# A change to a kernel

A Trainium2 kernel in raw Bass. Each change is traced through the code before it is run; then its result is given, and at the end why.

## The inputs

From the reference program:

~~~python
kernel_name = 'mk_pixart_seq_d4_seqx_r4_d05e4d'
~~~

The reference program's inputs, by name, type and shape:

~~~text
x: float32 [2, 1024, 256]
ctx_1024: float32 [2, 64, 256]
cond_1024: float32 [2, 256]
L0_xcond_Wq: float32 [256, 256]
L0_xcond_bq: float32 [256]
L0_xcond_Wkv: float32 [256, 512]
L0_xcond_bkv: float32 [512]
L0_xcond_Wp: float32 [256, 256]
L0_xcond_bp: float32 [256]
L0_xcond_Wss_q: float32 [256, 512]
L0_xcond_bss_q: float32 [512]
L0_xcond_Wss_kv: float32 [256, 512]
L0_xcond_bss_kv: float32 [512]
L1_xcond_ln_gamma: float32 [256]
L1_xcond_ln_beta: float32 [256]
L1_xcond_Wq: float32 [256, 256]
L1_xcond_Wk: float32 [256, 256]
L1_xcond_Wv: float32 [256, 256]
L1_xcond_router_W: float32 [768, 3]
L1_xcond_router_b: float32 [3]
L1_xcond_e_w1: float32 [3, 768, 512]
L1_xcond_e_b1: float32 [3, 512]
L1_xcond_e_w2: float32 [3, 512, 256]
L1_xcond_e_b2: float32 [3, 256]
L1_xcond_gate_w1: float32 [768, 256]
L1_xcond_gate_b1: float32 [256]
L1_xcond_gate_w2: float32 [256, 256]
L1_xcond_gate_b2: float32 [256]
L1_xcond_out_w: float32 [256, 256]
L1_xcond_out_b: float32 [256]
L2_xcond_W_mod: float32 [256, 1536]
L2_xcond_b_mod: float32 [1536]
L2_xcond_W_qkv: float32 [256, 768]
L2_xcond_b_qkv: float32 [768]
L2_xcond_W_proj: float32 [256, 256]
L2_xcond_b_proj: float32 [256]
L2_xcond_W_qc: float32 [256, 256]
L2_xcond_b_qc: float32 [256]
L2_xcond_W_kvc: float32 [256, 512]
L2_xcond_b_kvc: float32 [512]
L2_xcond_W_cproj: float32 [256, 256]
L2_xcond_b_cproj: float32 [256]
L2_xcond_W_mlp1: float32 [256, 1024]
L2_xcond_b_mlp1: float32 [1024]
L2_xcond_W_mlp2: float32 [1024, 256]
L2_xcond_b_mlp2: float32 [256]
L3_xcond_w_ada: float32 [256, 2304]
L3_xcond_b_ada: float32 [2304]
L3_xcond_w_qkv: float32 [256, 768]
L3_xcond_b_qkv: float32 [768]
L3_xcond_w_so: float32 [256, 256]
L3_xcond_b_so: float32 [256]
L3_xcond_w_q: float32 [256, 256]
L3_xcond_b_q: float32 [256]
L3_xcond_w_kv: float32 [256, 512]
L3_xcond_b_kv: float32 [512]
L3_xcond_w_co: float32 [256, 256]
L3_xcond_b_co: float32 [256]
L3_xcond_w_m1: float32 [256, 2048]
L3_xcond_b_m1: float32 [2048]
L3_xcond_w_m2: float32 [1024, 256]
L3_xcond_b_m2: float32 [256]
~~~

## The kernel

This version passes the check below. Parts that the changes do not touch are left out, as marked.

~~~python
from contextlib import ExitStack
import numpy as np
import concourse.bass as bass
import concourse.mybir as mybir
F32 = mybir.dt.float32
F32R = mybir.dt.float32r
ALU = mybir.AluOpType
ACT = mybir.ActivationFunctionType
X = mybir.AxisListType.X
P = 128
D = 256
KC = D // P
B = 2
L = 1024
T = L // P
NB = 2
TB = T // NB
BLK = TB * P
# ... lines 19 to 23 left out
E = 3
RH = 512
MC = E * RH // P
HID = 1024
NC_HID = HID // P
# ... lines 29 to 48 left out
N_LN, N_Q, N_RES = 8, 3, 8
NP = H // 2
N_RING = 2 + H * T + NP
N_KEY = 4 * T * NP + NP
KA = 4 * HD
N_SPR = 12 * 16
N_MROW = 4 * 16
UNITS = H * T
LEAD = 22
N_RA = 12 * 16
N_UNIT = T * KC
N_CU = NB * KC
def key_entries(p):
    return 2 * max(0, 2 * T * (p + 1) + 2 - LEAD) + p + 1
def bursts_of(n):
    u = n % (2 * T)
    if n < 4 or u == 4:
        return ()
    return {5: (n - 5,), 6: (n - 5,), 7: (n - 5, n - 4)}.get(u, (n - 4,))
def build(nc, out, g):
    es = ExitStack()
    with es:
        base = (nc.sbuf_base + 63) // 64 * 64
        top = [base]
        def at(name, shape, dt, offset):
            return nc.alloc_sbuf_tensor_at(name, shape, dt, offset=offset)
# ... lines 75 to 83 left out
        def sem(name):
            return es.enter_context(nc.semaphore(name))
# ... lines 86 to 114 left out
        hTlo = at("hTlo", [P, NB, KC, BLK], F32R, top[0])
        hT = keep("hT", [P, NB, KC, BLK])
# ... lines 117 to 130 left out
        RA = region(40 * 1024 + 64)
        RC1 = region(34 * 1024)
        RC2 = region(24 * 1024)
        RF = region(48 * 1024)
        assert top[0] <= nc.sbuf_usable_end, (top[0], nc.sbuf_usable_end)
        K1 = 1024
# ... lines 137 to 152 left out
        (w3a, w3b), e2 = weights(RC2, [("w3a", [P, KC, 2 * HID]), ("w3b", [P, NC_HID, D])])
# ... lines 154 to 192 left out
        pT = at("pT", [E, NB, BLK], F32, RF + 28 * K1)
        p_bc = at("p_bc", [P, NB, E, BLK], F32, RF + 32 * K1)
        rT = [at("rT_0", [P, KC, BLK], F32, RF + 44 * K1), at("rT_1", [P, KC, BLK], F32, RC2 + 20 * K1)]
        w1p = [at("w1hi", [P, E, KC, RH], F32R, RC1), at("w1lo", [P, E, KC, RH], F32R, RA + 4 * K1)]
        w2p = [at("w2hi", [P, MC, D], F32R, RC1 + 12 * K1), at("w2lo", [P, MC, D], F32R, RA + 16 * K1)]
        hs1 = at("hs1", [P, NB, KC, BLK], F32R, RC1 + 24 * K1)
        rtmp = at("rtmp", [P, BLK], F32, RC1 + 32 * K1)
        rhi = [at(f"rhi_{i}", [P, BLK], F32R, o) for i, o in enumerate((RA, RA + 2 * K1, RF + 12 * K1, RF + 14 * K1))]
        rlo = at("rlo", [P, 4, BLK], F32R, RF + 16 * K1)
        qx = at("qx", [P, 4, L], F32R, RA)
        kx = at("kx", [P, 4, L], F32R, RA + 16 * K1)
        dense = [at(n, [P, L], F32R, o) for n, o in (("q_hi", RC2 + 8 * K1), ("q_lo", RA + 32 * K1),
                                                     ("k_hi", RC2), ("k_lo", RC2 + 4 * K1))]
        v2 = at("v2", [P, T, H * VS + HD], F32, RC2 + 12 * K1)
        pt = at("pt", [P, 8, L], F32, RF + 16 * K1)
        full = [hT[:, qk].rearrange("p c q -> p (c q)") for qk in range(2)]
        accS = at("accS", [P, 2, BLK], F32, RF + 8 * K1)
        w1s = at("w1s", [P, 2, KC, HID], F32R, RA)
        w2s = at("w2s", [P, 2, NC_HID, D], F32R, RA + 16 * K1)
        hs = at("hs", [P, NB, 2, KC, BLK], F32R, RF + 24 * K1)
        gelu = at("gelu", [P, 4, BLK], F32, RA + 32 * K1)
# ... lines 214 to 219 stand in the diff
        kT3 = at("kT3", [P, NB, KC, BLK], F32, RA + 16 * K1)
        ps = es.enter_context(nc.psum_tensor("ps", [P, 8, 512], F32))
        consts_ld, ident_ld, rows_ld, ctx_ld = sem("consts_ld"), sem("ident_ld"), sem("rows_ld"), sem("ctx_ld")
        s_mod_ld, s_kv_ld, s_l1_ld, rc1_ld = sem("s_mod_ld"), sem("s_kv_ld"), sem("s_l1_ld"), sem("rc1_ld")
        ra_ld, rc2_ld, out_stored = sem("ra_ld"), sem("rc2_ld"), [sem("out_stored0"), sem("out_stored1")]
        x_ld = [sem("x_ld0"), sem("x_ld1")]
        set_pe, set_act, set_dve, set_pool = sem("set_pe"), sem("set_act"), sem("set_dve"), sem("set_pool")
        mrow_done, mrow_copied = sem("mrow_done"), sem("mrow_copied")
        dve_step, ctx_var, ctx_rstd = sem("dve_step"), sem("ctx_var"), sem("ctx_rstd")
        begun = sem("begun")
        ve_ready, rstd_ready, xhat_ready = sem("ve_ready"), sem("rstd_ready"), sem("xhat_ready")
        ln_turned, hT_ready = sem("ln_turned"), sem("hT_ready")
        q_done, qT_ready = sem("q_done"), sem("qT_ready")
        kblk_ready, kpair_ready, cm_ready, cm_read, cm_turned, maxT_ready, cs_ready, cs_exp, csum_done, cpv_done, co_ready = (sem(n) for n in (
            "kblk_ready", "kpair_ready", "cm_ready", "cm_read", "cm_turned", "maxT_ready", "cs_ready", "cs_exp", "csum_done", "cpv_done", "co_ready"))
        ts_ready, ts_read, top_marked, top_sub, top_exp, top_ready, tp_turned, tpT_ready, tpv_done, to_ready, to_turned, toT_ready = (sem(n) for n in (
            "ts_ready", "ts_read", "top_marked", "top_sub", "top_exp", "top_ready", "tp_turned", "tpT_ready", "tpv_done", "to_ready", "to_turned", "toT_ready"))
        y_done, yT_ready, y_turned, x_final = sem("y_done"), sem("yT_ready"), sem("y_turned"), sem("x_final")
        p1s_done, p1_sub, p1_exp, p1_ready, p1_turned, p1T_hi, p1T_ready, vw_hi, vw_ready = (sem(n) for n in (
            "p1s_done", "p1_sub", "p1_exp", "p1_ready", "p1_turned", "p1T_hi", "p1T_ready", "vw_hi", "vw_ready"))
        lg_done, lg_sub, lg_exp, lg_ready, lg_turned, pT_made = (sem(n) for n in (
            "lg_done", "lg_sub", "lg_exp", "lg_ready", "lg_turned", "pT_made"))
        g0_done, g1_done, g1_ready, g2_done, gT_ready, pbc_done, pbc_ready = (sem(n) for n in (
            "g0_done", "g1_done", "g1_ready", "g2_done", "gT_ready", "pbc_done", "pbc_ready"))
        e_hi, e_split, hs1_hi, hs1_lo, re_done = (sem(n) for n in ("e_hi", "e_split", "hs1_hi", "hs1_lo", "re_done"))
        ot_turned, passed = sem("ot_turned"), sem("passed")
        fill_ld, spread_ld, mrow_ld = sem("fill_ld"), [sem(f"spread_ld{i}") for i in range(4)], [sem("mrow_ld0"), sem("mrow_ld1")]
        h1_done, h1_act, h1_ready, w2_done = (sem(n) for n in (
# ... lines 248 to 253 stand in the diff
        st_ready, st_read, pv2_done, acc_read, mt_ready = (sem(n) for n in (
            "st_ready", "st_read", "pv2_done", "acc_read", "mt_ready"))
        w_hi, w_split, hs_lo, h2_lo = sem("w_hi"), sem("w_split"), sem("hs_lo"), sem("h2_lo")
        qk3_done, qk3_ready, v3_done, v3_ready, v3_clear = (sem(n) for n in (
            "qk3_done", "qk3_ready", "v3_done", "v3_ready", "v3_clear"))
        wk_ready, ws_ready, ws_read, wp_exp, wp_turned, wpT_ready, wpv_done, wo_ready = (sem(n) for n in (
# ... lines 260 to 269 left out
        def load_rows(eng, first, last):
            r = 0
            for i, name in enumerate(vectors):
# ... lines 273 to 285 left out
        def _(sp):
# ... lines 287 to 294 left out
            for tile, name, part in ((s_gev, "L1_xcond_gate_w1", 1), (s_gan, "L1_xcond_gate_w1", 2),
                                     (s_rev, "L1_xcond_router_W", 1), (s_ran, "L1_xcond_router_W", 2)):
                sp.dma_start(tile[:, :, :], rows(g[name][part * D:(part + 1) * D, :])).then_inc(s_l1_ld, 16)
# ... lines 298 to 321 left out
            def load_x0(b):
                sp.dma_start(x[:, 0:TB, :], g["x"][b, SHIFT:SHIFT + BLK, :].rearrange("(t p) d -> p t d", p=P)).then_inc(x_ld[0], 16)
            def sequence(b, more):
                xb = g["x"][b, :, :]
                sp.wait_ge(out_stored[1], b * 48 + 1)
                sp.dma_start(x[:, TB:T - 1, :], xb[SHIFT + BLK:L - SHIFT, :].rearrange("(t p) d -> p t d", p=P)).then_inc(x_ld[1], 16)
# ... lines 328 to 337 left out
                sp.dma_start(w3a[:, :, :], rows(g["L3_xcond_w_m1"])).then_inc(rc2_ld, 16)
                sp.dma_start(w3b[:, :, :], rows(g["L3_xcond_w_m2"])).then_inc(rc2_ld, 16)
                sp.wait_ge(w32_done, b * NB * NC_HID + NC_HID)
# ... lines 341 to 343 left out
                sp.dma_start(ob[SHIFT:SHIFT + BLK, :].rearrange("(t p) d -> p t d", p=P), x[:, 0:TB, :]).then_inc(out_stored[0], 16)
# ... lines 345 to 348 left out
                sp.dma_start(ob[SHIFT + BLK:L - SHIFT, :].rearrange("(t p) d -> p t d", p=P), x[:, TB:T - 1, :]).then_inc(out_stored[1], 16)
                sp.dma_start(ob[L - SHIFT:L, :], x[0:SHIFT, T - 1, :]).then_inc(out_stored[1], 16)
                sp.dma_start(ob[0:SHIFT, :], x[SHIFT:P, T - 1, :]).then_inc(out_stored[1], 16)
            sp.sem_inc(out_stored[1], 1)
# ... lines 353 to 360 left out
        def _(pe):
            def linear(bank, w, m, src):
                for c in range(KC):
                    ins = pe.matmul(ps[:, bank, :], w[:, c, m * P:(m + 1) * P], src[:, c, :],
                                    start=c == 0, stop=c == KC - 1)
                return ins
# ... lines 367 to 457 left out
            with pe.Fori(0, B) as b:
# ... lines 459 to 465 left out
                def residual(i, k, turn, w=None, o_wait=None, src=oT, bank=None):
                    if not turn:
                        bank = 4 * k + 2 if bank is None else bank
                        pe.wait_ge(*o_wait)
                        linear(bank, w, 0, src[:, k])
                        linear(bank + 1, w, 1, src[:, k]).then_inc(y_done, 1)
                    else:
                        bank = 4 * k if bank is None else bank
                        pe.wait_ge(yT_ready, b * 2 * N_RES + 2 * i + k + 1)
                        for t in range(TB):
                            for c in range(KC):
                                ins = pe.transpose(ps[:, bank + t // 2, t % 2 * D + c * P:t % 2 * D + (c + 1) * P],
                                                   yT[:, k, c, t * P:(t + 1) * P], ident[:, :])
                        ins.then_inc(y_turned, 1)
# ... lines 480 to 560 left out
                n0, j0 = b * 2 * MC, b * 2 * E
# ... lines 562 to 584 left out
                def logits(k):
# ... lines 586 to 588 left out
                    for t in range(TB):
                        rows, cols = slice(t * P, (t + 1) * P), slice(MC * P + D, MC * P + D + E)
# ... lines 591 to 628 left out
                def hidden_tokens(n):
# ... lines 630 to 634 left out
                    cols = slice(m % 4 * P, (m % 4 + 1) * P)
# ... lines 636 to 781 left out
                pe.wait_ge(hT_ready, b * (2 * N_LN + 2) + 6)
# ... lines 783 to 825 left out
                pe.wait_ge(hT_ready, b * (2 * N_LN + 2) + 8)
                linear(6, wproj, 0, hT[:, 1])
                residual(2, 0, True)
                linear(7, wproj, 1, hT[:, 1]).then_inc(y_done, 1)
                residual(2, 1, True)
                context_attention(1, 3, 8, wqc, 3, wcp)
                TERMS = ((0, 0), (1, 0), (0, 1))
                n0 = b * 2 * NC_HID
# ... lines 834 to 847 left out
                pe.wait_ge(w_split, b * 2 + 2)
                for k in range(NB):
                    pe.wait_ge(hT_ready, b * (2 * N_LN + 2) + 10 + k + 1)
                    for m in range(NC_HID + 2):
                        n = k * NC_HID + m
                        if m < NC_HID:
                            if n >= 4:
                                pe.wait_ge(h2_ready, n0 + n - 3)
                            hidden_features(k, m)
                        if m >= 2:
                            pe.wait_ge(h2_lo, n0 + n - 1)
# ... lines 859 to 867 left out
                def window_queries_keys(k):
                    pe.wait_ge(hT_ready, b * (2 * N_LN + 2) + 12 + k + 1)
# ... lines 870 to 885 left out
                def window_scores(u):
                    t, c = u // KC, u % KC
                    pe.wait_ge(wk_ready, u0 + u + 1)
                    if u == 0:
                        pe.wait_ge(v3_ready, b * NB + 1)
# ... lines 891 to 896 left out
                def window_turn(u):
                    pe.wait_ge(wp_exp, u0 + u + 1)
                    if u == 0:
                        pe.wait_ge(v3_ready, b * NB + NB)
# ... lines 901 to 936 left out
                def top_scores(t):
                    if t % TB == 0:
                        pe.wait_ge(qT_ready, b * 2 * N_Q + 4 + t // TB + 1)
# ... lines 940 to 947 left out
                def top_turn(t):
                    pe.wait_ge(top_ready, t0 + t + 1)
                    if t == 0:
                        pe.wait_ge(qT_ready, b * 2 * N_Q + 6)
# ... lines 952 to 964 left out
                def top_turn_outputs(t):
                    pe.wait_ge(to_ready, t0 + t + 1)
                    for c in range(KC):
                        ins = pe.transpose(ps[:, 2, c * P:(c + 1) * P], o_tok[:, t % 2, c * P:(c + 1) * P], ident[:, :])
                    ins.then_inc(to_turned, 1)
# ... lines 970 to 989 stand in the diff
                query(2, 0, 14, wq3)
                top_scores(0)
                ln(6, 1)
                query(2, 1, 14, wq3)
                top_scores(1)
                for t in range(TB):
                    top_scores(t + 2)
                    if t:
                        top_turn_outputs(t - 1)
                    top_turn(t)
                    top_values(t)
# ... lines 1001 to 1035 stand in the diff
                ln(7, 1, 2)
                down(7)
                for n in range(NC_HID, 2 * NC_HID + 2):
                    if n < 2 * NC_HID:
                        up(n)
                    if n == NC_HID + 2:
                        residual(7, 0, True, bank=6)
                    if n >= NC_HID + 2:
                        down(n - 2)
                residual(7, 1, True, bank=0)
        @block.scalar
        def _(act):
            def affine(dst, src, scale, bias):
                return act.activation(dst, src, ACT.Identity, bias=bias, scale=scale)
# ... lines 1050 to 1076 left out
            for bb in range(B):
                for e in range(E):
                    act.activation(vw2[:, bb, e * RH:(e + 1) * RH], ps[:, 2 + bb * E + e, :], ACT.Copy)
                act.activation(vw2[:, bb, MC * P:MC * P + D], ps[:, 1, bb * D:(bb + 1) * D], ACT.Copy)
            act.wait_ge(set_dve, 7)
            for bb in range(B):
                ins = act.activation(vw2[:, bb, MC * P + D:MC * P + D + E], ps[:, 0, D + bb * 4:D + bb * 4 + E], ACT.Copy)
            ins.then_inc(set_act, 1)
            with act.Fori(0, B) as b:
                act.wait_ge(begun, b + 1)
                def ln(i, k, cols, bank=None):
                    bank = 4 * k if bank is None else bank
                    act.wait_ge(ln_turned, b * 2 * N_LN + 2 * i + k + 1)
                    for c in range(KC):
                        if cols is None:
                            ins = act.activation(hT[:, k, c, :], ps[:, bank + c, :], ACT.Copy)
                        else:
                            table, scale, bias = cols
                            ins = affine(hT[:, k, c, :], ps[:, bank + c, :], table[:, scale + c:scale + c + 1], table[:, bias + c:bias + c + 1])
                        if i == 4:
                            ins = affine(hs[:, k, 0, c, :], ps[:, bank + c, :], table[:, scale + c:scale + c + 1], table[:, bias + c:bias + c + 1])
                    ins.then_inc(hT_ready, 1)
                    if i == 1:
# ... lines 1100 to 1105 stand in the diff
                        ins = affine(qT[:, k, c, :], ps[:, 4 * k + 2 + c, :], 1.0, colT[:, col + c:col + c + 1])
                    ins.then_inc(qT_ready, 1)
                def residual(k, bank, scale, bias):
                    for c in range(KC):
                        ins = affine(yT[:, k, c, :], ps[:, bank + c, :], 1.0 if scale is None else mod[:, scale + c:scale + c + 1],
                                     bias[:, c:c + 1])
                    ins.then_inc(yT_ready, 1)
                def context_attention(i, norm, norm_cols, col, done, scale, bias, next_ln, cols):
                    h0, u0 = b * 2 * NB + NB * i, b * 2 * N_CU + N_CU * i
                    def maxima(k):
                        act.wait_ge(cm_turned, h0 + k + 1)
                        act.activation(maxT[:, k, :], ps[:, 6 * k, :], ACT.Copy).then_inc(maxT_ready, 1)
                    def exp(u):
# ... lines 1119 to 1121 left out
                        for r in range(0, 4, 2):
                            act.activation(ctxT[:, u % 2, r:r + 2, :], ps[:, r:r + 2, :], ACT.Exp, scale=QK_SCALE).then_inc(cs_exp, 1)
# ... lines 1124 to 1139 left out
                def evidence_exp(k):
                    act.wait_ge(p1_sub, b * NB + k + 1)
                    act.activation(p1[:, k, :, 0, :], p1[:, k, :, 0, :], ACT.Exp, scale=L1_SCALE).then_inc(p1_exp, 1)
                def evidence_turned(k):
                    act.wait_ge(p1_turned, b * NB + k + 1)
                    act.activation(p1T[:, k, :], ps[:, 2 + 3 * k, :], ACT.Copy).then_inc(p1T_hi, 1)
# ... lines 1146 to 1158 left out
                n0 = b * NB * MC
# ... lines 1160 to 1163 left out
                for n in range(NB * MC):
                    m = n % MC
                    act.wait_ge(h1_done, n0 + n + 1)
                    if n >= 4:
                        act.wait_ge(w2_done, n0 + n - 3)
# ... lines 1169 to 1190 left out
                def high_parts(c, qk):
# ... lines 1192 to 1195 left out
                    else:
                        act.activation(dense[2 * qk][:, :], full[qk], ACT.Copy).then_inc(hi_ready, 1)
# ... lines 1198 to 1202 left out
                def maximum_rows(p):
                    act.activation(mxT[:, p % 2, :], ps[0:4 * T, next_key(), 0:P], ACT.Copy).then_inc(st_read, 1)
                def probabilities(p, u):
                    for half in range(2):
# ... lines 1207 to 1210 left out
                        act.activation(pt[:, u % 8, half * 512:(half + 1) * 512], ps[:, bank, :], ACT.Exp, scale=QK_SCALE).then_inc(st_read, 1)
                def outputs(p):
# ... lines 1213 to 1215 left out
                    act.activation(accS[:, p % 2, :], ps[:, 7, :], ACT.Copy).then_inc(acc_read, 1)
# ... lines 1217 to 1244 left out
                for k in range(NB):
# ... lines 1246 to 1248 left out
                    ins.then_inc(hT_ready, 1)
# ... lines 1250 to 1253 left out
                n0 = b * NB * NC_HID
                def mlp_out(done, k, scale, bias):
                    act.wait_ge(done, n0 + k * NC_HID + NC_HID)
                    residual(k, 4 + 2 * k, scale, bias)
                for n in range(NB * NC_HID):
                    act.wait_ge(h2_done, n0 + n + 1)
                    if n >= 4:
                        act.wait_ge(w22_done, n0 + n - 3)
# ... lines 1262 to 1282 left out
                def window_exp(u):
                    act.wait_ge(ws_read, u0 + u + 1)
                    act.activation(prob[:, u % 2, :], prob[:, u % 2, :], ACT.Exp, scale=QK_SCALE).then_inc(wp_exp, 1)
                def window_copy(u):
# ... lines 1287 to 1289 left out
                    act.activation(wprobT[:, u % 2, :, :], ps[:, 4:6, :].rearrange("p a (j q) -> p (a j) q", q=P), ACT.Copy).then_inc(wpT_ready, 1)
# ... lines 1291 to 1303 left out
                def top_copy(t):
                    act.wait_ge(ts_ready, t0 + t + 1)
                    if t >= 3:
                        act.wait_ge(tp_turned, 2 * t0 + 2 * t - 4)
                    act.activation(prob3[:, t % 3, :], ps[:, 0:2, :].rearrange("p a n -> p (a n)"), ACT.Copy).then_inc(ts_read, 1)
                def exp(t):
                    act.wait_ge(top_sub, t0 + t + 1)
                    act.activation(prob3[:, t % 3, :], prob3[:, t % 3, :], ACT.Exp, scale=QK_SCALE).then_inc(top_exp, 1)
                def turned(t):
                    for half in range(2):
# ... lines 1314 to 1316 left out
                        act.activation(probT[:, t % 2, 4 * half:4 * half + 4, :], ps[:, 2 + half, :].rearrange("p (j q) -> p j q", q=P), ACT.Copy).then_inc(tpT_ready, 1)
                def outputs3(t):
                    act.wait_ge(to_turned, t0 + t + 1)
                    act.activation(oT[:, t // TB, :, t % TB * P:(t % TB + 1) * P], ps[:, 2, 0:D].rearrange("p (c q) -> p c q", c=KC), ACT.Copy).then_inc(toT_ready, 1)
# ... lines 1321 to 1323 left out
                def hidden(n):
                    k, m = n // NC_HID, n % NC_HID
                    act.wait_ge(h3_done, 2 * n0 + 2 * n + 1)
                    if m >= 4:
                        act.wait_ge(w32_done, n0 + n - 3)
                    act.activation(gate3[k][:, m % 4, :], ps[:, 4, :], ACT.Silu, bias=colT[:, C_BM13 + m:C_BM13 + m + 1])
# ... lines 1330 to 1335 stand in the diff
                ln(6, 0, (mod, M3_SC_CA, M3_SH_CA))
                query(2, 0, C_BQ3C)
                top_copy(0)
                ln(6, 1, (mod, M3_SC_CA, M3_SH_CA))
                query(2, 1, C_BQ3C)
                top_copy(1)
                top_copy(2)
# ... lines 1343 to 1383 stand in the diff
            steps = [0]
            def link(ins):
                steps[0] += 1
                ins.then_inc(dve_step, 1)
                dve.wait_ge(dve_step, steps[0])
            dve.wait_ge(ctx_ld, 16)
            link(dve.bn_stats(s_st[:, 0:6], s_ctx[:, :]))
            link(dve.bn_aggr(s_st[:, 6:8], s_st[:, 0:6]))
            dve.tensor_scalar(s_st[:, 8:9], s_st[:, 7:8], EPS5, None, ALU.add)
            dve.tensor_scalar(s_st[:, 9:10], s_st[:, 7:8], EPS6, None, ALU.add).then_inc(ctx_var, 1)
            dve.wait_ge(ctx_rstd, 1)
            for v in range(2):
                dve.tensor_scalar(s_xh[:, v, :], s_ctx[:, :], s_st[:, 6:7], s_st[:, 10 + v:11 + v], ALU.subtract, ALU.mult)
# ... lines 1397 to 1459 left out
            with dve.Fori(0, B) as b:
                dve.sem_clear(dve_step)
                steps[0] = 0
                def statistics(i, k):
# ... lines 1464 to 1469 left out
                    dve.tensor_scalar(ve[:, k, :], mv[:, k, :, 1], EPS5 if i < 2 else EPS6, None, ALU.add).then_inc(ve_ready, 1)
                def normalise(i, k):
                    dve.wait_ge(rstd_ready, b * 2 * N_LN + 2 * i + k + 1)
                    for t in range(TB):
                        ins = dve.tensor_scalar(xhat[:, TB * k + t, :], x[:, TB * k + t, :], mv[:, k, t, 0:1], rstd[:, k, t:t + 1], ALU.subtract, ALU.mult)
                    ins.then_inc(xhat_ready, 1)
                def residual(i, k, bank=None):
                    bank = 4 * k if bank is None else bank
                    dve.wait_ge(y_turned, b * 2 * N_RES + 2 * i + k + 1)
                    return dve.tensor_tensor(x[:, TB * k:TB * (k + 1), :].rearrange("p t d -> p (t d)"),
                                             x[:, TB * k:TB * (k + 1), :].rearrange("p t d -> p (t d)"),
                                             ps[:, bank:bank + 2, :].rearrange("p a n -> p (a n)"), ALU.add)
# ... lines 1482 to 1499 left out
                def outputs(t, bank, u0, done, turned, ready):
# ... lines 1501 to 1506 left out
                    dve.tensor_tensor(o_tok[:, t % 2, :].rearrange("p (j a d) -> p j a d", j=HC, a=2), o[:, :, 0:2 * HD].rearrange("p j (a d) -> p j a d", a=2),
                                      r.unsqueeze(3).broadcast_to([P, HC, 2, HD]), ALU.mult).then_inc(ready, 1)
                def context_attention(i, step):
# ... lines 1510 to 1517 left out
                    def divide(u):
                        bank = (4, 6, 4, 0)[u]
                        dve.wait_ge(csum_done, u0 + u + 1)
                        link(dve.reciprocal(rs2[:, u % 2, :], ps[:, bank + 1, :]))
                        dve.wait_ge(cpv_done, u0 + u + 1)
                        dve.tensor_tensor(oT[:, u // KC, u % KC, :], ps[:, bank, :], rs2[:, u % 2, :], ALU.mult).then_inc(co_ready, 1)
# ... lines 1524 to 1547 left out
                def evidence_centre(k):
# ... lines 1549 to 1551 left out
                    dve.tensor_tensor(p1[:, k, :, 0, :], sc, r1m[:, k, :].unsqueeze(2).broadcast_to([P, TB, S]), ALU.subtract).then_inc(p1_sub, 1)
# ... lines 1553 to 1559 left out
                def evidence_lo(k):
                    dve.wait_ge(p1T_hi, b * NB + k + 1)
                    dve.tensor_tensor(p1lo[:, k, :], ps[0:S, 2 + 3 * k, :], p1T[0:S, k, :].bitcast(F32), ALU.subtract).then_inc(p1T_ready, 1)
                def tokens1_lo(k):
# ... lines 1564 to 1566 left out
                    dve.tensor_tensor(hTlo[:, k, :, :], hT[:, k, :, :], hs1[:, k, :, :].bitcast(F32), ALU.subtract).then_inc(hs1_lo, 1)
                def logits_centre(k):
# ... lines 1569 to 1573 left out
                    dve.tensor_tensor(lg[:, k, :, :], lg[:, k, :, :], rm[:, k, :].unsqueeze(2).broadcast_to([P, TB, E]), ALU.subtract).then_inc(lg_sub, 1)
                def logits_divide(k):
# ... lines 1576 to 1578 left out
                    dve.tensor_tensor(lg[:, k, :, :], lg[:, k, :, :], rm[:, k, :].unsqueeze(2).broadcast_to([P, TB, E]), ALU.mult).then_inc(lg_ready, 1)
# ... lines 1580 to 1582 left out
                n0, j0 = b * NB * MC, b * 2 * E
# ... lines 1584 to 1679 left out
                def low_parts(qk):
                    dve.wait_ge(hi_ready, b * 2 * KC + qk + 1)
                    col = (C_BQ2, C_BK2)[qk]
                    dve.scalar_tensor_tensor(dense[2 * qk + 1][:, :], place(), colT[:, col:col + 1], dense[2 * qk][:, :].bitcast(F32),
                                             ALU.add, ALU.subtract).then_inc(ring_read, 1)
# ... lines 1685 to 1687 left out
                def maxima(p):
                    dve.wait_ge(ring_read, u0 + uses[0])
                    link(dve.tensor_copy(mhl[:, p % 2, :, 0, :], mm[:, p % 2, :, :]))
                    dve.tensor_tensor(mhl[:, p % 2, :, 1, :], mm[:, p % 2, :, :], mhl[:, p % 2, :, 0, :].bitcast(F32), ALU.subtract).then_inc(mt_ready, 1)
# ... lines 1692 to 1716 left out
                n0 = b * NB * NC_HID
                def tokens_lo(k):
                    dve.wait_ge(hT_ready, b * (2 * N_LN + 2) + 10 + k + 1)
                    dve.tensor_tensor(hs[:, k, 1, :, :], hT[:, k, :, :], hs[:, k, 0, :, :].bitcast(F32), ALU.subtract).then_inc(hs_lo, 1)
                def hidden_lo(n):
                    dve.wait_ge(h2_ready, n0 + n + 1)
                    dve.tensor_tensor(gelus[1][:, n % 4, :], gelu[:, n % 4, :], gelus[0][:, n % 4, :].bitcast(F32), ALU.subtract).then_inc(h2_lo, 1)
# ... lines 1724 to 1740 left out
                def add_v3(k):
# ... lines 1742 to 1750 left out
                    ins.then_inc(v3_ready, 1)
                w0 = b * N_UNIT
                def window_centre(u):
# ... lines 1754 to 1758 left out
                    dve.tensor_tensor(prob[:, u % 2, :].rearrange("p (h s) -> p h s", s=P), sc,
                                      mx[:, u % 2, 0:HC].unsqueeze(2).broadcast_to([P, HC, P]), ALU.subtract).then_inc(ws_read, 1)
                def window_divide(u):
# ... lines 1762 to 1765 left out
                    dve.tensor_tensor(oT[:, t // TB, c, t % TB * P:(t % TB + 1) * P], ps[:, 6 + u % 2, 0:P], r, ALU.mult).then_inc(wo_ready, 1)
# ... lines 1767 to 1787 left out
                def best(t):
                    dve.wait_ge(ts_read, t0 + t + 1)
                    dve.sem_inc(passed, 1)
                    for h in range(H):
                        ins = dve.max(m8[:, t % 2, h, 0:8], scores_by_head(t)[:, h, :])
                    link(ins)
                def mark(t):
                    for h in range(H):
                        ins = dve.match_replace(taken_by_head(t)[:, h, :], m8[:, t % 2, h, 0:8], scores_by_head(t)[:, h, :], LOWEST)
                    ins.then_inc(top_marked, 1)
                    dve.wait_ge(top_marked, t0 + t + 1)
                    dve.sem_inc(passed, 1)
                def next_best(t):
                    for h in range(H):
                        ins = dve.max(m8[:, t % 2, h, 8:16], taken_by_head(t)[:, h, :])
                    link(ins)
                def mark_next(t):
# ... lines 1805 to 1880 stand in the diff
        def _(pool):
            pool.memset(s_silu[:, :, :], 0.0)
            pool.memset(s_cond[:, :, :], 0.0)
            pool.memset(minus_half[:, :], -0.5).then_inc(set_pool, 1)
            pool.wait_ge(set_pool, 1)
            pool.wait_ge(ctx_var, 1)
            pool.tensor_tensor(s_st[:, 10:12], s_st[:, 8:10], minus_half[:, 0:2], ALU.pow).then_inc(ctx_rstd, 1)
            with pool.Fori(0, B) as b:
                def ln(i, blocks=range(NB)):
                    for k in blocks:
                        pool.wait_ge(ve_ready, b * 2 * N_LN + 2 * i + k + 1)
                        pool.tensor_tensor(rstd[:, k, :], ve[:, k, :], minus_half[:, :], ALU.pow).then_inc(rstd_ready, 1)
                ln(0)
                pool.wait_ge(xhat_ready, b * 2 * N_LN + 2)
                pool.tensor_copy(vw[:, :], vw2[:, b, :]).then_inc(vw_hi, 1)
                pool.wait_ge(vw_hi, b + 1)
                pool.tensor_tensor(vw[S:2 * S, :], vw2[S:2 * S, b, :], vw[S:2 * S, :].bitcast(F32), ALU.subtract).then_inc(vw_ready, 1)
                pool.wait_ge(vw_ready, b + 1)
                pool.wait_ge(ra_ld, b * N_RA + N_RA)
                pool.sem_inc(passed, 1)
                for i, (parts, w, dims) in enumerate(((w1p, w1, "p e c n -> p (e c n)"), (w2p, w2, "p m n -> p (m n)"))):
                    hi, lo, whole = (t[(slice(None),) * len(t.shape)].rearrange(dims) for t in (parts[0], parts[1], w))
                    pool.tensor_copy(hi, whole).then_inc(e_hi, 1)
                    pool.wait_ge(e_hi, b * 2 + i + 1)
                    pool.tensor_tensor(lo, whole, hi.bitcast(F32), ALU.subtract).then_inc(e_split, 1)
                ln(1)
                ln(2)
                def spread(p):
# ... lines 1909 to 1914 left out
                    if p == 0 or p >= 4:
                        pool.sem_inc(passed, 1)
                    for qk, wide in enumerate((qx, kx)):
                        for e in range(2):
                            r = 32 * (p % 4) + HD * e
                            for i, part in enumerate(((0, 1, 0), (0, 0, 1))[qk]):
                                pool.dma_start(wide[64 * e + HD * i:64 * e + HD * (i + 1), p % 4, :], dense[2 * qk + part][r:r + HD, :]).then_inc(spread_ld[p % 4], 16)
                def maximum_rows(p):
                    pool.wait_ge(st_read, b * N_KEY + key_entries(p))
                    pool.sem_inc(passed, 1)
# ... lines 1925 to 1932 left out
                pool.sem_inc(passed, 1)
# ... lines 1934 to 1938 left out
                pool.sem_inc(passed, 1)
                for i, wide in enumerate((qx, kx)):
# ... lines 1941 to 1943 left out
                for p in range(NP):
                    maximum_rows(p)
                    if p == 0:
                        for qk in range(2):
                            pool.wait_ge(hi_ready, b * 2 * KC + 2 + qk + 1)
                            pool.tensor_tensor(dense[2 * qk + 1][:, :], full[qk], dense[2 * qk][:, :].bitcast(F32), ALU.subtract).then_inc(lo_ready, 1)
# ... lines 1950 to 1952 left out
                pool.wait_ge(pv2_done, b * T * NP + T * NP)
                pool.wait_ge(xhat_ready, b * 2 * N_LN + 8)
                pool.wait_ge(rc1_ld, b * 9 * 16 + 9 * 16)
                pool.sem_inc(passed, 1)
                for i, (parts, w) in enumerate(((w1s, wm1), (w2s, wm2))):
# ... lines 1958 to 1963 stand in the diff
                pool.sem_inc(passed, 1)
                pairs = v3[:, :, :, :].rearrange("p t (j o) d -> p (t j) o d", o=2)
                pool.memset(pairs[:, :, 0, HD:2 * HD], 0.0)
                pool.memset(pairs[:, :, 1, 0:HD], 0.0).then_inc(v3_clear, 1)
                ln(5, (1,))
                u0 = b * N_UNIT
                for u in range(N_UNIT):
# ... lines 1971 to 1975 left out
                    pool.tensor_tensor(wkblk[:, u % 2, :, :], kT3[:, t // TB, c, t % TB * P:(t % TB + 1) * P].unsqueeze(1).broadcast_to([P, HC, P]),
                                       head_mask[:, :].unsqueeze(2).broadcast_to([P, HC, P]), ALU.mult).then_inc(wk_ready, 1)
                ln(6)
                t0 = b * T
                def centre(t):
# ... lines 1981 to 1991 stand in the diff
    head_mask = (row[:, None] // HD == np.arange(HC)).astype(np.float32)
    ones_ctx = (row[:, None] // S == np.arange(64 - 2 * HD)).astype(np.float32)
    ones_win = np.zeros((P, 2, 2 * HD), np.float32)
    ones_win[:, 0, :HD] = 1
    ones_win[:, 1, HD:] = 1
# ... lines 1997 to 2023 left out
~~~

## The check

Each version is built for the chip and then run in the instruction-level simulator with its race detector on. The run must end, and the outputs must be finite and agree with the reference within bounds. A version can fail by a data race, a semaphore race, a deadlock, NaN or inf, wrong values, a read of memory that it has not written, or a refusal by the build. The simulator fills memory that was never written with NaN and refuses most reads of bytes that still belong to an earlier tile.

## Change 1, to the kernel above

~~~diff
--- before.py
+++ after.py
@@ -214,6 +214,12 @@
         gelus = [at("gelu_hi", [P, 4, BLK], F32R, RF + 16 * K1), at("gelu_lo", [P, 4, BLK], F32R, RF + 40 * K1)]
         gate3 = [at("gate3_0", [P, 4, BLK], F32, RA), at("gate3_1", [P, 4, BLK], F32, RF + 16 * K1)]
         up3 = [at("up3_0", [P, 4, BLK], F32, RA + 8 * K1), at("up3_1", [P, 4, BLK], F32, RF + 24 * K1)]
+        w3ap = [at("w3a_hi", [P, KC, 2 * HID], F32R, RC1 + 6 * K1), at("w3a_lo", [P, KC, 2 * HID], F32R, RC2)]
+        w3b_hi = [at("w3b_hi0", [P, NC_HID // 2, D], F32R, RC1), at("w3b_hi1", [P, NC_HID // 2, D], F32R, RC1 + 22 * K1)]
+        w3b_lo = at("w3b_lo", [P, NC_HID, D], F32R, RC2 + 16 * K1)
+        hs3 = [at("hs3_0", [P, KC, BLK], F32R, RF + 44 * K1), at("hs3_1", [P, KC, BLK], F32R, RF + 32 * K1)]
+        prod_lo = [at("prod_lo0", [P, 4, BLK], F32R, RA), at("prod_lo1", [P, 4, BLK], F32R, RF + 16 * K1)]
+        prod_hi = [at("prod_hi0", [P, 4, BLK], F32R, RA + 8 * K1), at("prod_hi1", [P, 4, BLK], F32R, RF + 24 * K1)]
         taken = at("taken", [P, 2, H * S], F32, RA + 16 * K1)
         prob3 = at("prob3", [P, 3, H * S], F32, RA + 24 * K1)
         v3 = at("v3", [P, T, H, 32], F32, RA)
@@ -248,6 +254,7 @@
             "h1_done", "h1_act", "h1_ready", "w2_done"))
         h2_done, h2_ready, w22_done = sem("h2_done"), sem("h2_ready"), sem("w22_done")
         h3_done, h3_read, h3_ready, w32_done = sem("h3_done"), sem("h3_read"), sem("h3_ready"), sem("w32_done")
+        w3_hi, w3_split, hs3_hi, hs3_lo, h3_prod, h3_hi = (sem(n) for n in ("w3_hi", "w3_split", "hs3_hi", "hs3_lo", "h3_prod", "h3_hi"))
         v_done, v_ready, v2_clear = sem("v_done"), sem("v_ready"), sem("v2_clear")
         ring_ready, ring_read, hi_ready, lo_ready, full_done, full_ready = (sem(n) for n in (
             "ring_ready", "ring_read", "hi_ready", "lo_ready", "full_done", "full_ready"))
@@ -970,20 +977,36 @@
                 n0 = b * NB * NC_HID
                 def up(n):
                     k, m = n // NC_HID, n % NC_HID
+                    def halves(terms, inc):
+                        for i in range(2):
+                            for wp, part in terms:
+                                src = hTlo[:, k] if part else hs3[k]
+                                for c in range(KC):
+                                    ins = pe.matmul(ps[:, 4 + i, :], w3ap[wp][:, c, (NC_HID * i + m) * P:(NC_HID * i + m + 1) * P], src[:, c, :],
+                                                    start=(wp, part, c) == (0, 0, 0), stop=(part, c) == (1, KC - 1))
+                            if inc:
+                                ins.then_inc(h3_done, 1)
                     if m == 0:
-                        pe.wait_ge(hT_ready, b * (2 * N_LN + 2) + 16 + k + 1)
+                        pe.wait_ge(hs3_hi, b * NB + k + 1)
                     if n == 0:
-                        pe.wait_ge(rc2_ld, b * 32 + 32)
+                        pe.wait_ge(w3_split, b * 3 + 3)
                     else:
                         pe.wait_ge(h3_read, n0 + n)
-                    linear(4, w3a, m, hT[:, k]).then_inc(h3_done, 1)
-                    linear(5, w3a, NC_HID + m, hT[:, k]).then_inc(h3_done, 1)
+                    if m == 0:
+                        halves(TERMS[0:2], False)
+                        pe.wait_ge(hs3_lo, b * NB + k + 1)
+                        halves(TERMS[2:], True)
+                    else:
+                        halves(TERMS, True)
                 def down(n):
                     k, m = n // NC_HID, n % NC_HID
                     pe.wait_ge(h3_ready, n0 + n + 1)
+                    hi = w3b_hi[m // 4][:, m % 4]
                     for j in range(KC):
-                        ins = pe.matmul(ps[:, 6 * (1 - k) + j, :], w3b[:, m, j * P:(j + 1) * P], gate3[k][:, m % 4, :],
-                                        start=m == 0, stop=m == NC_HID - 1)
+                        cols = slice(j * P, (j + 1) * P)
+                        for i, (w, part) in enumerate(((hi[:, cols], prod_hi), (w3b_lo[:, m, cols], prod_hi), (hi[:, cols], prod_lo))):
+                            ins = pe.matmul(ps[:, 6 * (1 - k) + j, :], w, part[k][:, m % 4, :],
+                                            start=m == 0 and i == 0, stop=m == NC_HID - 1 and i == 2)
                     ins.then_inc(w32_done, 1)
                 ln(6, 0)
                 residual(5, 1, True)
@@ -1001,35 +1024,35 @@
                 top_turn_outputs(3)
                 residual(6, 0, False, wco, (toT_ready, t0 + TB), bank=6)
                 top_scores(6)
+                residual(6, 0, True, bank=6)
                 top_turn(4)
-                residual(6, 0, True, bank=6)
                 top_values(4)
                 top_scores(7)
+                top_turn_outputs(4)
                 ln(7, 0, 6)
                 up(0)
-                top_turn_outputs(4)
                 top_turn(5)
+                up(1)
                 top_values(5)
-                up(1)
                 down(0)
                 up(2)
                 top_turn_outputs(5)
                 down(1)
                 up(3)
                 top_turn(6)
+                down(2)
                 top_values(6)
-                down(2)
                 up(4)
                 top_turn_outputs(6)
                 down(3)
                 up(5)
                 top_turn(7)
+                down(4)
                 top_values(7)
-                down(4)
-                up(6)
+                down(5)
                 top_turn_outputs(7)
                 residual(6, 1, False, wco, (toT_ready, t0 + T), bank=2)
-                down(5)
+                up(6)
                 residual(6, 1, True, bank=2)
                 up(7)
                 down(6)
@@ -1100,6 +1123,10 @@
                         for c in range(KC):
                             ins = affine(hs1[:, k, c, :], ps[:, bank + c, :], table[:, scale + c:scale + c + 1], table[:, bias + c:bias + c + 1])
                         ins.then_inc(hs1_hi, 1)
+                    if i == 7:
+                        for c in range(KC):
+                            ins = affine(hs3[k][:, c, :], ps[:, bank + c, :], table[:, scale + c:scale + c + 1], table[:, bias + c:bias + c + 1])
+                        ins.then_inc(hs3_hi, 1)
                 def query(i, k, col):
                     act.wait_ge(q_done, b * 2 * N_Q + 2 * i + k + 1)
                     for c in range(KC):
@@ -1330,6 +1357,10 @@
                     act.wait_ge(h3_done, 2 * n0 + 2 * n + 2)
                     col = C_BM13 + NC_HID + m
                     affine(up3[k][:, m % 4, :], ps[:, 5, :], 1.0, colT[:, col:col + 1]).then_inc(h3_read, 1)
+                def product_hi(n):
+                    k, m = n // NC_HID, n % NC_HID
+                    act.wait_ge(h3_prod, n0 + n + 1)
+                    act.activation(prod_hi[k][:, m % 4, :], gate3[k][:, m % 4, :], ACT.Copy).then_inc(h3_hi, 1)
                 def mlp3_out(k):
                     act.wait_ge(w32_done, n0 + k * NC_HID + NC_HID)
                     residual(k, 6 * (1 - k), M3_G_ML, mod[:, M_BG + 8:M_BG + 8 + KC])
@@ -1343,41 +1374,52 @@
                 exp(0)
                 turned(0)
                 for t in range(1, TB):
+                    outputs3(t - 1)
                     exp(t)
                     top_copy(t + 2)
-                    outputs3(t - 1)
                     turned(t)
+                outputs3(3)
                 exp(4)
-                outputs3(3)
                 residual6(0, 6)
                 top_copy(6)
                 turned(4)
+                top_copy(7)
+                outputs3(4)
                 exp(5)
-                top_copy(7)
                 ln(7, 0, (mod, M3_SC_ML, M3_SH_ML), 6)
                 hidden(0)
-                outputs3(4)
                 turned(5)
+                hidden(1)
+                product_hi(0)
                 exp(6)
-                hidden(1)
+                product_hi(1)
                 hidden(2)
                 outputs3(5)
+                product_hi(2)
                 hidden(3)
                 turned(6)
+                product_hi(3)
                 exp(7)
                 hidden(4)
                 outputs3(6)
+                product_hi(4)
                 hidden(5)
                 turned(7)
-                hidden(6)
+                product_hi(5)
                 outputs3(7)
                 residual6(1, 2)
+                hidden(6)
+                product_hi(6)
                 hidden(7)
+                product_hi(7)
                 ln(7, 1, (mod, M3_SC_ML, M3_SH_ML), 2)
                 for n in range(NC_HID, 2 * NC_HID):
                     hidden(n)
                     if n == NC_HID:
                         mlp3_out(0)
+                    else:
+                        product_hi(n - 1)
+                product_hi(2 * NC_HID - 1)
                 mlp3_out(1)
         @block.vector
         def _(dve):
@@ -1805,76 +1847,57 @@
                     for h in range(H):
                         ins = dve.match_replace(taken_by_head(t)[:, h, :], m8[:, t % 2, h, 8:16], taken_by_head(t)[:, h, :], LOWEST)
                     link(ins)
-                def take_top(t):
-                    best(t)
-                    mark(t)
-                    next_best(t)
-                    mark_next(t)
                 def mask(t):
                     dve.wait_ge(top_exp, t0 + t + 1)
                     dve.scalar_tensor_tensor(prob3[:, t % 3, :], taken[:, t % 2, :], LOWEST, prob3[:, t % 3, :], ALU.is_equal, ALU.mult).then_inc(top_ready, 1)
                 def divide(t):
                     outputs(t, 3, t0, tpv_done, to_turned, to_ready)
                 n0 = b * NB * NC_HID
+                def tokens3_lo(k):
+                    dve.wait_ge(hs3_hi, b * NB + k + 1)
+                    dve.tensor_tensor(hTlo[:, k, :, :], hT[:, k, :, :], hs3[k][:, :, :].bitcast(F32), ALU.subtract).then_inc(hs3_lo, 1)
                 def times(n):
                     k, m = n // NC_HID, n % NC_HID
                     dve.wait_ge(h3_read, n0 + n + 1)
-                    dve.tensor_tensor(gate3[k][:, m % 4, :], gate3[k][:, m % 4, :], up3[k][:, m % 4, :], ALU.mult).then_inc(h3_ready, 1)
+                    dve.tensor_tensor(gate3[k][:, m % 4, :], gate3[k][:, m % 4, :], up3[k][:, m % 4, :], ALU.mult).then_inc(h3_prod, 1)
+                def product_lo(n):
+                    k, m = n // NC_HID, n % NC_HID
+                    dve.wait_ge(h3_hi, n0 + n + 1)
+                    dve.tensor_tensor(prod_lo[k][:, m % 4, :], gate3[k][:, m % 4, :], prod_hi[k][:, m % 4, :].bitcast(F32), ALU.subtract).then_inc(h3_ready, 1)
                 def add(k, bank):
                     link(residual(6, k, bank))
                     statistics(7, k)
-                take_top(0)
-                take_top(1)
-                mask(0)
-                take_top(2)
-                divide(0)
-                mask(1)
-                take_top(3)
-                divide(1)
-                mask(2)
-                best(4)
-                mark(4)
-                divide(2)
-                mask(3)
-                next_best(4)
-                mark_next(4)
-                best(5)
-                divide(3)
-                mask(4)
-                mark(5)
-                next_best(5)
-                add(0, 6)
-                mark_next(5)
-                normalise(7, 0)
-                best(6)
-                divide(4)
-                mask(5)
-                mark(6)
-                times(0)
-                next_best(6)
-                mark_next(6)
-                times(1)
-                divide(5)
-                best(7)
-                mask(6)
-                mark(7)
-                times(2)
-                next_best(7)
-                times(3)
-                mark_next(7)
-                divide(6)
-                times(4)
-                mask(7)
+                for t in range(T):
+                    best(t)
+                    if t == TB + 1:
+                        add(0, 6)
+                    mark(t)
+                    if 1 <= t <= TB + 1:
+                        divide(t - 1)
+                    if t == TB + 1:
+                        normalise(7, 0)
+                    next_best(t)
+                    if t > TB + 1:
+                        divide(t - 1)
+                    mark_next(t)
+                    mask(t)
                 times(5)
+                product_lo(5)
                 divide(7)
                 times(6)
                 add(1, 2)
+                product_lo(6)
+                normalise(7, 1)
                 times(7)
-                normalise(7, 1)
+                product_lo(7)
+                tokens3_lo(1)
                 for n in range(NC_HID, 2 * NC_HID):
                     times(n)
-                    if n == NC_HID + 1:
+                    if n > NC_HID:
+                        product_lo(n - 1)
+                    if n == NC_HID + 2:
                         residual(7, 0, 6).then_inc(x_final, 1)
+                product_lo(2 * NC_HID - 1)
                 residual(7, 1, 0).then_inc(x_final, 1)
                 dve.wait_ge(x_final, b * NB + NB)
         @block.gpsimd
@@ -1958,6 +1981,17 @@
                     pool.tensor_copy(parts[:, 0, :, :], w[:, :, :]).then_inc(w_hi, 1)
                     pool.wait_ge(w_hi, b * 2 + i + 1)
                     pool.tensor_tensor(parts[:, 1, :, :], w[:, :, :], parts[:, 0, :, :].bitcast(F32), ALU.subtract).then_inc(w_split, 1)
+                def split3(i, hi, lo, whole):
+                    pool.tensor_copy(hi, whole).then_inc(w3_hi, 1)
+                    pool.wait_ge(w3_hi, b * 3 + i + 1)
+                    pool.tensor_tensor(lo, whole, hi.bitcast(F32), ALU.subtract).then_inc(w3_split, 1)
+                pool.wait_ge(rc2_ld, b * 32 + 32)
+                pool.wait_ge(w_split, b * 2 + 2)
+                pool.sem_inc(passed, 1)
+                split3(0, w3ap[0][:, :, :], w3ap[1][:, :, :], w3a[:, :, :])
+                pool.wait_ge(q_done, b * 2 * N_Q + 4)
+                pool.sem_inc(passed, 1)
+                split3(1, w3b_hi[0][:, :, :], w3b_lo[:, 0:NC_HID // 2, :], w3b[:, 0:NC_HID // 2, :])
                 ln(4)
                 ln(5, (0,))
                 pool.wait_ge(h2_done, b * NB * NC_HID + NB * NC_HID)
@@ -1981,11 +2015,37 @@
                     pool.wait_ge(top_marked, t0 + t + 1)
                     sc = prob3[:, t % 3, :].rearrange("p (h s) -> p h s", s=S)
                     pool.tensor_tensor(sc, sc, m8[:, t % 2, :, 0].unsqueeze(2).broadcast_to([P, H, S]), ALU.subtract).then_inc(top_sub, 1)
-                for t in range(6):
+                def tokens3_lo(k):
+                    pool.wait_ge(hs3_hi, b * NB + k + 1)
+                    pool.tensor_tensor(hTlo[:, k, :, :], hT[:, k, :, :], hs3[k][:, :, :].bitcast(F32), ALU.subtract).then_inc(hs3_lo, 1)
+                n0 = b * NB * NC_HID
+                def times(n):
+                    pool.wait_ge(h3_read, n0 + n + 1)
+                    pool.tensor_tensor(gate3[0][:, n % 4, :], gate3[0][:, n % 4, :], up3[0][:, n % 4, :], ALU.mult).then_inc(h3_prod, 1)
+                def product_lo(n):
+                    pool.wait_ge(h3_hi, n0 + n + 1)
+                    pool.tensor_tensor(prod_lo[0][:, n % 4, :], gate3[0][:, n % 4, :], prod_hi[0][:, n % 4, :].bitcast(F32), ALU.subtract).then_inc(h3_ready, 1)
+                centre(0)
+                pool.wait_ge(v3_ready, b * NB + NB)
+                pool.sem_inc(passed, 1)
+                split3(2, w3b_hi[1][:, :, :], w3b_lo[:, NC_HID // 2:, :], w3b[:, NC_HID // 2:, :])
+                for t in range(1, 5):
                     centre(t)
                 ln(7, (0,))
+                centre(5)
+                tokens3_lo(0)
+                times(0)
+                product_lo(0)
+                times(1)
                 centre(6)
+                product_lo(1)
+                times(2)
+                product_lo(2)
+                times(3)
                 centre(7)
+                product_lo(3)
+                times(4)
+                product_lo(4)
                 ln(7, (1,))
 def constants():
     row = np.arange(P)
~~~

### Trace

1. Hunks, in the diff's order.
 - New tiles: `w3ap` (RC1+6K and RC2), `w3b_hi` (RC1, RC1+22K), `w3b_lo` (RC2+16K), `hs3` (RF+44K, RF+32K), `prod_lo` and `prod_hi` on the addresses of `gate3` and `up3`.
 - Six semaphores: `w3_hi, w3_split, hs3_hi, hs3_lo, h3_prod, h3_hi`.
 - PE `up`: three terms into banks 4 and 5; `down`: three terms into banks 6, 7 or 0, 1; new interleaving.
 - ScalarE: `hs3` in `ln(7)`, `product_hi`, new order.
 - VectorE: loop over `t`, `tokens3_lo`, `times` incrementing `h3_prod`, `product_lo` incrementing `h3_ready`.
 - GpSimd: `split3` three times, `tokens3_lo(0)`, `times` and `product_lo` for n = 0..4.

2. Sizes. `[P, 2, 2048]` in 4 bytes is 16 KiB, so `w3a_hi` is RC1+6K..22K; `w3b_hi0` is RC1..4K and `w3b_hi1` is 22K..26K, all inside 34 KiB. `w3a_lo` and `w3b_lo` take 16 + 8 = 24 KiB, the size of RC2, over `w3a` and `w3b`. `hs3_0` ends at RF+48K. Nothing overruns. The low parts are written in place by an elementwise subtract at the same offsets. `hTlo` and `hT` both start at `top[0]`, so `tokens3_lo` is in place too.

3. Are the new bytes written before PE reads them? `up(0)` waits `w3_split` at `b * 3 + 3`, which all three `split3` calls fill, all on GpSimd. `split3` waits `w3_hi` between its two instructions, as the Trainium skill's GPSIMD page warns that consecutive Pool instructions are no barrier. `hs3_hi` is incremented by the last activation of `ln(7, k)`, and `up` waits it at m = 0. The `hTlo` term waits `hs3_lo`. What other tenants of RC1 and RF did earlier rests partly on left-out lines.

4. The accumulation. `TERMS` is (0,0), (1,0), (0,1). `start` is true only at (0,0,0), and `stop` at (part, c) = (1, 1), which comes only in the last term. With m = 0 the two `halves` calls give `start` in the first and `stop` in the second, and each bank is its own group. `inc` is true in one call only, so `h3_done` rises by 2 per n, matching `2 * n0 + 2 * n + 2`. In `down`, `start` is m = 0, i = 0 and `stop` m = 7, i = 2. PE operands are all F32R. This closes.

5. PSUM reuse. Bank 6 is read by `ln(7, 0, ..., 6)` before `hs3_hi`, and `down(0)` follows `up(0)`, which waited it. Banks 4 and 5 are rewritten only after `h3_read` at n0 + n. Closed.

6. Could the new interleaving deadlock? At t = 5, `add(0, 6)` needs `residual(6, 0, True)`, which needs `outputs3(3)` and so `divide(3)`, issued at t = 4. `exp(5)` needs `centre(5)`, after `ln(7, (0,))`, which needs the statistics of `add(0, 6)`, earlier on VectorE. `product_hi(0)` follows `hidden(1)`, which needs `up(1)` after `top_turn(5)` and `mask(5)`. `times(1)` precedes `centre(6)`, and `product_hi(1)` follows `exp(6)`, consistent with `product_lo(1)` after `centre(6)`. At the end, `exp(7)` follows `product_hi(3)`, whose `times(3)` is before `centre(7)`. `divide(7)` needs `top_values(7)` after `down(4)`, which needs GpSimd's `product_lo(4)`. No cycle is found.

7. Slot reuse. `hidden(n)` with m >= 4 waits `w32_done` at n0 + n - 3, so `down(n - 4)` has read slot n % 4 before `gate3` overwrites it. `product_hi` overwrites `up3` after `times(n)`, by `h3_prod`. Closed.

8. Semaphores now fed by two engines: `h3_prod`, `h3_ready`, `hs3_lo`. For `h3_prod`, GpSimd's `times(4)` makes 5 and VectorE's `times(5)` makes 6. `times(5)` waits `h3_read` 6 from `hidden(5)`, which ScalarE issues after `product_hi(4)`, which waited `h3_prod` 5. The order holds. For `hs3_lo`, the second increment follows `ln(7, 1)`, after `up(0)` has used the first. That one closes.

9. Does `h3_ready` have such an order? GpSimd's `product_lo(4)` should bring it from 4 to 5, and VectorE's `product_lo(5)` from 5 to 6. `down(4)` waits 5. `product_lo(4)` starts when `h3_hi` is 5, from `product_hi(4)`. `product_lo(5)` waits `h3_hi` 6, from `product_hi(5)`. ScalarE's order is `product_hi(4)`, `hidden(5)`, `turned(7)`, `product_hi(5)`; none of these waits on the completion of GpSimd's `product_lo(4)`.

10. Indirect paths for the same pair. `hidden(5)` needs `up(5)`, which follows `down(3)` on PE, so only `h3_ready` 4 is proven; its slot wait is `w32_done` 2. `turned(7)` needs `top_turn(7)`, and PE issues `up(5)`, `top_turn(7)`, `down(4)`, so `down(4)` is later. `top_turn(7)` needs `mask(7)`, `exp(7)` and `centre(7)`; GpSimd issues `centre(7)`, `product_lo(3)`, `times(4)`, `product_lo(4)`, so `centre(7)` proves nothing. VectorE's `divide(7)`, which would come after `down(4)`, is issued after `product_lo(5)`. No path is left.

11. Consequence. With GpSimd slow in `product_lo(4)`, VectorE's increment can bring `h3_ready` to 5. `down(4)` then proceeds and reads `prod_lo[0]` slot 0 while GpSimd may still be writing it. The architecture page of the Trainium skill says engines run independently and synchronise only through semaphores, so nothing else orders them. The wait at 5 can be met by either engine's increment.

12. Weighing. The arithmetic, spaces and issue order hold. The handover of `h3_ready` from GpSimd to VectorE between n = 4 and n = 5 is unordered on the printed lines. A detector that examines orderings would report the ambiguous semaphore first, with the read of `prod_lo` as its consequence. The forecast is a semaphore race.

Verdict before the run: it fails with a semaphore race (chance of passing: 12 in 100).

### Result

The version failed with a semaphore race.

~~~text
SemaphoreRace: DVE (I-10438) increments semaphore 203:h3_ready from 5 to 6 and is not ordered after PE (I-5591)'s wait for it >= 5, which can be met by Pool (I-11010) (incremented it to 5) and also by this update: on hardware the wait may pass after either.
~~~

## Trying a fix

Steps 9 to 11 found this fault. PE's wait for `h3_ready` >= 5 is `down(4)`; Pool's 4 to 5 is `product_lo(4)`; DVE's 5 to 6 is `product_lo(5)`. The repair makes DVE wait for 5 first, as a wait at `down(4)` could not tell the increments apart.

~~~diff
--- before.py
+++ after.py
@@ -1883,4 +1883,5 @@
                     mask(t)
                 times(5)
+                dve.wait_ge(h3_ready, n0 + 5)
                 product_lo(5)
                 divide(7)
~~~

DVE's increment now comes after all five Pool increments that `down(4)` counts, so only `product_lo(4)` can bring the count to 5. No cycle appears: `product_lo(4)` needs `h3_hi` 5, which `product_hi(4)` gives before anything of n = 5 is split, and `centre(7)` follows only `exp(7)`'s own inputs. `h3_prod` and `hs3_lo` already have such an order. The remaining risk is a second fault in the reuse of RC1, RC2 or RF, which rests on left-out lines. Chance of passing: 82 in 100.

The patched version passed the check.

The run confirms the added wait on `h3_ready` at `n0 + 5`; a chip was not tried. It cures the fault. It gives up an overlap: VectorE's `product_lo(5)` cannot start before GpSimd's `product_lo(4)` is done. `divide(7)` was meant to come after that in any case, since it needs `top_values(7)`, which PE issues after `down(4)`. The forecast's "`centre(7)` follows only `exp(7)`'s own inputs" is loose: `centre(7)` waits for `top_marked` and comes before `exp(7)`. Its remark on RC1, RC2 and RF names left-out lines.

## Why change 1 failed

The deciding rule comes from how the detector treats a wait for at least a count: an increment that the wait did not count is safe when ordered after the wait, or after the increments that it counted. The added wait supplies the second order. Before the change VectorE alone incremented `h3_ready`, so its own order protected every wait. A chip could be harmed: the Trainium skill says engines synchronise only through semaphores, so `down(4)` could read slot 0 of `prod_lo[0]` while it is being written.

The trace in hindsight. Steps 9 and 10 decided it, by finding no path that orders `product_lo(5)` after `product_lo(4)` or after `down(4)`.

Step 5 is false for n = 0: "Banks 4 and 5 are rewritten only after `h3_read` at n0 + n". `up(0)` waits for `w3_split` at `b * 3 + 3` instead; only later n wait on `h3_read`. What orders `up(0)` after earlier users of those banks lies partly in left-out lines.

Step 2's in-place claim for `w3a_lo` and `w3b_lo` rests on left-out lines of `weights`, and step 3 says as much for the earlier tenants. The patched version keeps the order of the instructions and ends, which agrees with step 6's finding of no cycle. Step 8 holds: `h3_prod` and `hs3_lo` also have two producers, stayed as they were, and the patched version passed.

To carry over. When a change hands a producer role from one engine to another in mid-loop on one counting semaphore, check at the handover that the second engine's first increment is ordered after the first engine's last one, or after the consumer's wait for it.
